# A change to a kernel

A Trainium2 kernel in Tile. Each change is traced through the code before it is run; then its result is given, and at the end why.

## The inputs

From the reference program:

~~~python
kernel_name = 'mk_decoder_postln_d1_seqx_r2_0d2d95'
~~~

The reference program's inputs, by name, type and shape:

~~~text
x: float32 [8, 512, 512]
ctx_1024: float32 [8, 512, 512]
mask_BxS2_bf1: bool [8, 512]
L0_attn_ln_w: float32 [512]
L0_attn_ln_b: float32 [512]
L0_attn_in_proj_w: float32 [512, 2048]
L0_attn_conv_w: float32 [1024, 4]
L0_attn_conv_b: float32 [1024]
L0_attn_x_proj_w: float32 [1024, 64]
L0_attn_dt_proj_w: float32 [32, 1024]
L0_attn_dt_proj_b: float32 [1024]
L0_attn_A_log: float32 [1024, 16]
L0_attn_D_param: float32 [1024]
L0_attn_out_proj_w: float32 [1024, 512]
L0_attn_res_scale: float32 [1]
L0_xattn_Wq: float32 [512, 512]
L0_xattn_bq: float32 [512]
L0_xattn_Wk: float32 [512, 512]
L0_xattn_bk: float32 [512]
L0_xattn_Wv: float32 [512, 512]
L0_xattn_bv: float32 [512]
L0_xattn_Wo: float32 [512, 512]
L0_xattn_bo: float32 [512]
L0_ffn_wg: float32 [32, 512]
L0_ffn_w1: float32 [32, 512, 512]
L0_ffn_w2: float32 [32, 512, 512]
L0_ffn_w3: float32 [32, 512, 512]
L0_ffn_sw1: float32 [512, 512]
L0_ffn_sw2: float32 [512, 512]
L0_ffn_sw3: float32 [512, 512]
~~~

## The kernel

This version passes the check below. Parts that the changes do not touch are left out, as marked.

~~~python
from contextlib import ExitStack
import concourse.bass as bass
import concourse.tile as tile
from concourse import mybir
from concourse.masks import make_identity
F32 = mybir.dt.float32
I32 = mybir.dt.int32
U8 = mybir.dt.uint8
AF = mybir.ActivationFunctionType
ALU = mybir.AluOpType
AX = mybir.AxisListType
PSUM = bass.MemoryType.PSUM
DRAM = bass.MemoryType.DRAM
P = 128
B, S, D = 8, 512, 512
DC = D // P
EPS = 1e-5
LN_EXP = "natural_log_exp_and_others"
DI = 1024
NST = 16
RANK = 32
CC = DI // P
T = 256
NT_ = T // P
NG = 4
HP = P // 2
NPB = 3
NH = 16
HD = 32
SC = S // P
E = 32
K = 4
G = 8
EG = E // G
LG = 4
N = B * S
CAP = int(1.25 * N * K / E)
SLOTS = E * CAP
CJ = CAP // P
HALF = CAP // 2
ROW = D + E + 1
def rsqrt(nc, pool, var, n, name):
# ... lines 43 to 46 left out
    nc.scalar.activation(r, r, AF.Exp, scale=-0.5)
# ... lines 48 to 50 left out
    nc.vector.tensor_scalar(m, m, -0.5, 1.5, ALU.mult, ALU.add)
    o = pool.tile([P, n], F32, tag=f"{name}o")
    nc.vector.tensor_tensor(o, r, m, ALU.mult)
    return o
def layernorm(nc, pool, tiles, outs, name):
    n = len(tiles)
    mv = pool.tile([P, n, 2], F32, tag=f"{name}mv")
    for j, t in enumerate(tiles):
        st = pool.tile([P, 6], F32, tag=f"{name}st")
        nc.vector.bn_stats(st, t)
        nc.vector.bn_aggr(mv[:, j, :], st)
    r = rsqrt(nc, pool, mv[:, :, 1], n, name)
    for j, (t, o) in enumerate(zip(tiles, outs)):
        nc.vector.tensor_scalar(o, t, mv[:, j, 0:1], r[:, j : j + 1], ALU.subtract, ALU.mult)
def layers(ctx, tc, a, x1d, filld, based, xbuf):
    nc = tc.nc
    cp = ctx.enter_context(tc.tile_pool(name="l_const", bufs=1))
    sm = ctx.enter_context(tc.tile_pool(name="l_small", bufs=2))
# ... lines 69 to 75 stand in the diff
    psy = ctx.enter_context(tc.tile_pool(name="l_psy", bufs=1, space=PSUM))
    pss = ctx.enter_context(tc.tile_pool(name="l_pss", bufs=2, space=PSUM))
    pso = ctx.enter_context(tc.tile_pool(name="l_pso", bufs=1, space=PSUM))
    ident = cp.tile([P, P], F32, name="l_ident")
    make_identity(nc, ident)
    twice = cp.tile([P, HP], F32, name="l_twice")
    nc.vector.tensor_tensor(twice, ident[:, 0:HP], ident[:, HP:P], ALU.add)
    def const(name, shape, src):
        t = cp.tile(shape, F32, name=f"l_{name}")
        nc.sync.dma_start(t, src)
# ... lines 86 to 88 left out
    lnw = const("lnw", [P, DC], a["ln_w"])
    lnb = const("lnb", [P, DC], a["ln_b"])
    cw = const("cw", [P, CC, 4], rows(a["conv_w"]))
    cb = const("cb", [P, CC], a["conv_b"])
    w_x = const("w_x", [P, CC, RANK + 2 * NST], rows(a["x_proj_w"]))
    w_dt = const("w_dt", [RANK, DI], a["dt_proj_w"])
    b_dt = const("b_dt", [P, CC], a["dt_proj_b"])
    dpar = const("dpar", [P, CC], a["D_param"])
    rs = const("rs", [P, 1], a["res_scale"].partition_broadcast(P))
    aneg = cp.tile([P, CC, 2, NST // NG, NG // 2], F32, name="l_aneg")
# ... lines 99 to 108 left out
    conv_tail = cp.tile([P, CC, 3], F32, name="l_conv_tail")
    state = cp.tile([P, CC, NST // NG, NG], F32, name="l_state")
    das = [cp.tile([P, NG, T + 1], F32, name=f"l_da{i}") for i in range(2)]
    for da in das:
# ... lines 113 to 117 left out
    bo = const("bo", [P, D], a["bo"].partition_broadcast(P))
# ... lines 119 to 121 left out
    before = cp.tile([P, P], F32, name="l_before")
# ... lines 123 to 139 left out
    first = cp.tile([P, SC, E], F32, name="l_first")
    nc.gpsimd.iota(
        first, pattern=[[0, SC], [CAP, E]], base=-SLOTS, channel_multiplier=0, allow_small_or_imprecise_dtypes=True
    )
    taken = cp.tile([P, SC + 1, E], F32, name="l_taken")
    nc.gpsimd.memset(taken, 0.0)
    qas, kas = [], []
    for i in range(NPB):
        qas.append(cp.tile([P, S], F32, name=f"l_qa{i}"))
        kas.append(cp.tile([P, S], F32, name=f"l_ka{i}"))
        for t in (qas[i], kas[i]):
            for r0 in (HD, 2 * HD + HD):
                nc.gpsimd.memset(t[r0 : r0 + HD], 1.0)
    va = cp.tile([P, SC, NH // 2, 3 * HD], F32, name="l_va")
    nc.gpsimd.memset(va[:, :, :, HD : 2 * HD], 1.0)
    mu8 = p3.tile([P, D], F32, tag="row", name="mu8").bitcast(U8)[0:B, 0:S]
    nc.sync.dma_start(mu8, a["mask"])
    fl = p3.tile([P, D], F32, tag="row", name="fl")
    nc.vector.tensor_copy(fl[0:B, :], mu8)
# ... lines 159 to 165 stand in the diff
    nc.gpsimd.memset(zero, 0.0)
    nc.gpsimd.iota(zero.bitcast(I32)[:, D + E :], pattern=[[0, 1]], base=N, channel_multiplier=1)
    nc.sync.dma_start(based[N : N + P, :], zero[:, 0:D])
    def clear(e):
        nc.sync.dma_start(
            xbuf[e * CAP : (e + 1) * CAP, :].rearrange("(j p) d -> p j d", p=P),
            zero.unsqueeze(1).to_broadcast([P, CJ, ROW]),
        )
    def pieces():
# ... lines 175 to 181 stand in the diff
            order += (outs if i else []) + zs + (xs if i + 1 < n else [])
        order += outs
        got = None
        for src in order + [None]:
            nxt = None
            if src is not None:
                nxt = p2.tile([P, 4 * 2 * P], F32, tag="wm", name="wm").rearrange(
                    "p (c f) -> p c f", c=src.shape[1]
                )
                nc.sync.dma_start(nxt, src)
            if got is not None:
                yield got
            got = nxt
    piece = pieces()
    def load_x(b, t, f):
        f["xt"] = xt = p1.tile([P, NT_, D], F32, tag="xt", name="xt")
        nc.sync.dma_start(xt, a["x"][b, t * T : (t + 1) * T, :].rearrange("(j p) d -> p j d", p=P))
    def norm_x(f):
# ... lines 200 to 218 stand in the diff
        for i in range(2):
            for dc in range(DC):
                nc.tensor.matmul(
                    ps[:, i, :],
                    w[:, dc, i * P : (i + 1) * P],
                    f["xnT"][:, dc, :],
                    start=(dc == 0),
                    stop=(dc == DC - 1),
                )
        return ps
# ... lines 229 to 255 stand in the diff
        tc.keep_in_program_order(nc.scalar.preload_act_table_set(LN_EXP))
    def x_proj(f):
        psd = psm.tile([P, 2, T], F32, tag="mm", name="ps_d")
        for c in range(CC):
# ... lines 260 to 269 stand in the diff
            t = bcp.tile([P, NG // 2, T], F32, tag="bc", name="bc")
            for r in range(2):
                n0 = r0 + r * NG // 2
                nc.sync.dma_start(
                    t[r * HP : (r + 1) * HP], f["scr"][n0 : n0 + NG // 2, :].partition_broadcast(HP)
                )
            got.append(t.unsqueeze(1).to_broadcast([P, 2, NG // 2, T]))
# ... lines 277 to 315 stand in the diff
        else:
# ... lines 317 to 323 stand in the diff
        if t < S // T - 1:
            nc.vector.tensor_copy(last, h[:, :, T : T + 1])
        return h
    def collect(c, g, h, bc, py):
        steps = h.rearrange("p (j m) t -> p j m t", j=2)[:, :, :, 1:]
        nc.vector.tensor_tensor(steps, steps, bc[1], ALU.mult)
        for m in range(NG // 2):
            for j in range(2):
                s = (g, m, c % 2)
                nc.tensor.matmul(
                    py[j * HP : (j + 1) * HP, c % 2, :],
                    twice,
                    h[:, j * 2 + m, 1:],
                    start=(s == (0, 0, 0)),
                    stop=(s == (NST // NG - 1, NG // 2 - 1, 1)),
                )
    def gated(q, f, py):
        xs, zs = f["xs"].pop(q), f["zs"]
        for i in range(2):
            c = 2 * q + i
            nc.vector.scalar_tensor_tensor(
                xs[:, i, :], xs[:, i, :], dpar[:, c : c + 1], py[:, i, :], ALU.mult, ALU.add
# ... lines 346 to 373 stand in the diff
        nc.sync.dma_start(w, rows(a[name]))
    def new(shape, name):
# ... lines 376 to 388 stand in the diff
        nc.vector.tensor_tensor(sc, pl, wide(m1, [E]), ALU.subtract)
        nc.scalar.activation(sc, sc, AF.Exp)
        nc.vector.tensor_reduce(m1, sc, AX.X, ALU.add)
        nc.vector.reciprocal(m1, m1)
        nc.vector.tensor_tensor(sc, sc, wide(m1, [E]), ALU.mult)
        gs = new([G], "g_gs")
        nc.vector.tensor_reduce(gs.unsqueeze(3), sc.rearrange("p j (g e) -> p j g e", g=G), AX.X, ALU.max)
        rank = new([G], "g_rank")
        for j in range(SC):
            other = gs[:, j : j + 1, :].to_broadcast([P, G, G])
            own = gs[:, j, :].unsqueeze(2).to_broadcast([P, G, G])
            eq = gm.tile([P, G, G], F32, tag="g_eq", name="g_eq")
            nc.vector.tensor_tensor(eq, other, own, ALU.is_equal)
            nc.vector.tensor_tensor(eq, eq, lower, ALU.mult)
            gt = gm.tile([P, G, G], F32, tag="g_gt", name="g_gt")
            nc.vector.tensor_tensor(gt, other, own, ALU.is_gt)
            nc.vector.tensor_tensor(gt, gt, eq, ALU.add)
            nc.vector.tensor_reduce(rank[:, j, :].unsqueeze(2), gt, AX.X, ALU.add)
        nc.vector.tensor_scalar(rank, rank, float(LG), None, ALU.is_lt)
        kept = rank.unsqueeze(3).to_broadcast([P, SC, G, EG])
        work = new([E], "g_work")
# ... lines 410 to 413 left out
        picked = []
        w = new([K], "g_w")
        for k in range(K):
# ... lines 417 to 421 left out
            nc.vector.tensor_tensor(oh, oh, early, ALU.mult)
            m2 = new([1], "g_m2")
            nc.vector.tensor_reduce(m2, oh, AX.X, ALU.max)
            nc.vector.tensor_tensor(oh, early, wide(m2, [E]), ALU.is_equal)
            if k < K - 1:
                nc.vector.scalar_tensor_tensor(work, oh, -4.0, work, ALU.mult, ALU.add)
            picked.append(oh)
        ws = new([1], "g_ws")
        nc.vector.tensor_reduce(ws, w, AX.X, ALU.add)
        nc.vector.tensor_scalar(ws, ws, 1e-9, None, ALU.add)
        nc.vector.reciprocal(ws, ws)
        any_ = new([E], "g_any")
        nc.vector.tensor_tensor(any_, picked[0], picked[1], ALU.add)
        nc.vector.tensor_tensor(any_, any_, picked[2], ALU.add)
        nc.vector.tensor_tensor(any_, any_, picked[3], ALU.add)
        nc.vector.tensor_tensor(sc, sc, any_, ALU.mult)
        nc.vector.tensor_tensor(x2t[:, :, D : D + E], sc, wide(ws, [E]), ALU.mult)
# ... lines 439 to 459 stand in the diff
        ds_ = new([K], "g_ds")
        for k in range(K):
            nc.vector.tensor_tensor(picked[k], picked[k], pos, ALU.mult)
            nc.vector.tensor_reduce(ds_[:, :, k : k + 1], picked[k], AX.X, ALU.add)
        dest = gm.tile([P, SC, K], I32, tag="g_dest", name="dest")
        nc.vector.tensor_scalar(dest, ds_, float(SLOTS), None, ALU.add)
        for j in range(SC):
            for k in range(K):
                put = nc.gpsimd.indirect_dma_start(
                    out=xbuf,
                    out_offset=bass.IndirectOffsetOnAxis(ap=dest[:, j, k : k + 1], axis=0),
                    in_=x2t[:, j, :],
                    in_offset=None,
                    bounds_check=SLOTS - 1,
                    oob_is_err=False,
                )
                tc.declare_no_dep(put.ins, group="slots", reason="other slots")
                tc.add_to_no_dep_group("slots", put.ins)
    def units(b):
# ... lines 479 to 485 stand in the diff
            st["cT"] = cT = quad("s2", "cT")
            nc.sync.dma_start(cT, rows(a["ctx"][b]))
            st["mk"] = mk = p1.tile([P, S], U8, tag="mk", name="mk")
# ... lines 489 to 506 stand in the diff
                nc.tensor.matmul(ps, lhs(dc), rhs(dc), start=(dc == 0), stop=(dc == DC - 1))
            return ps
        def values(pc):
            if pc == 0:
# ... lines 511 to 538 stand in the diff
            for j in range(2):
                r0, r1 = (i % 2) * 2 * HD + j * HD, j * 2 * HD
                nc.sync.dma_start(qa[r1 : r1 + HD, :], st["qT"][r0 : r0 + HD, i // 2, :])
                nc.sync.dma_start(ka[r1 : r1 + HD, :], st["kT"][r0 : r0 + HD, i // 2, :])
                nc.sync.dma_start(ka[r1 + HD : r1 + HD + 1, :], filld[b : b + 1, :])
        def maximum(i, lt):
            qa, ka = st[i]
            if lt == 0:
                st["mx", i] = p2.tile([P, SC, 2], F32, tag="mx", name="mx")
            ps = pss.tile([P, 2, S], F32, tag="sc", name="ps_s")
# ... lines 549 to 573 stand in the diff
                if i == 0:
                    st["attT"] = quad("s2", "attT")
            po, eT = st["po"], st.pop(("eT", i, kc))
            for j in range(2):
                nc.tensor.matmul(
                    po[j * 2 * HD : (j + 1) * 2 * HD, :],
                    va[:, kc, i, j * HD : (j + 2) * HD],
                    eT[:, j, :],
                    start=(kc == 0),
                    stop=(kc == SC - 1),
# ... lines 584 to 599 stand in the diff
            nc.scalar.activation(r, total, AF.Ln)
            nc.scalar.activation(r, r, AF.Exp, scale=-1.0)
            nc.vector.tensor_tensor(total, total, r, ALU.mult)
            nc.vector.scalar_tensor_tensor(total, total, -2.0, r, ALU.add, ALU.mult)
            nc.vector.scalar_tensor_tensor(
                attT[:, oc, :], attT[:, oc, :], -1.0, total, ALU.mult, ALU.mult
            )
        def output(lt):
# ... lines 608 to 622 stand in the diff
                st["x2T"] = quad("s4", "x2T")
# ... lines 624 to 630 stand in the diff
                st["hT"] = quad("s3", "hT")
            if name == "sw3" and ic == 0:
# ... lines 633 to 661 stand in the diff
        late = []
        def max_at(m):
            if late:
                add(0.4, negate, late.pop())
            if m < pairs * SC:
                add(0.9, maximum, m // SC, m % SC)
                if m % SC == SC - 1:
                    late.append(m // SC)
        for m in range(ahead):
            max_at(m)
        add(0, load, "sw1")
        for n in range(pairs * SC + 4):
            i, k = n // SC, n % SC
            if k == 0 and i + 2 < pairs:
                add(0, spread, i + 2)
            max_at(n + ahead)
            if i < pairs:
                add(0.9, weigh, i, k)
            if 0 < n <= pairs * SC:
                add(0.9, gather, (n - 1) // SC, (n - 1) % SC)
            if n > 3 and (n - 3) % (2 * SC) == 0:
                add(0, divide, (n - 3) // (2 * SC) - 1)
        add(0, fetch, 0)
# ... lines 685 to 703 stand in the diff
    psb = psm.tile([P, D], F32, tag="mm", name="ps_bo")
    for dc in range(DC):
        nc.vector.tensor_copy(rep[:, dc * P : (dc + 1) * P], bv[:, dc : dc + 1].to_broadcast([P, P]))
        nc.tensor.matmul(
            psb, rep[:, dc * P : (dc + 1) * P], loaded["Wo"][:, dc, :], start=(dc == 0), stop=(dc == DC - 1)
        )
# ... lines 710 to 735 stand in the diff
                if (q, g) != (CC // 2 - 1, NST // NG - 1):
# ... lines 737 to 743 stand in the diff
                    gated(q - 1, f, py)
# ... lines 745 to 795 stand in the diff
    wp = ctx.enter_context(tc.tile_pool(name="e_w", bufs=2))
    p2 = ctx.enter_context(tc.tile_pool(name="e_p2", bufs=2))
    psh = ctx.enter_context(tc.tile_pool(name="e_psh", bufs=4, space=PSUM))
    pst = ctx.enter_context(tc.tile_pool(name="e_pst", bufs=2, space=PSUM))
    pso = ctx.enter_context(tc.tile_pool(name="e_pso", bufs=2, space=PSUM))
    ident = cp.tile([P, P], F32, name="e_ident")
    make_identity(nc, ident)
    def load(e):
        got = []
        xe = p2.tile([P, CJ, ROW], F32, tag="xe", name="xe")
        nc.sync.dma_start(xe, xbuf[e * CAP : (e + 1) * CAP, :].rearrange("(j p) d -> p j d", p=P))
        got.append(xe)
        for n in ("w1", "w3", "w2"):
            w = wp.tile([P, DC, D], F32, tag=n, name=n)
            nc.sync.dma_start(w, a[n][e].rearrange("(c p) f -> p c f", p=P))
            got.append(w)
        return got
    nxt = load(0)
    for e in range(E):
# ... lines 815 to 817 left out
        for j in range(CJ):
            ps = pst.tile([P, D], F32, tag="tr", name="ps_t")
# ... lines 820 to 822 left out
        hT = p2.tile([P, DC, CAP], F32, tag="hT", name="hT")
        for ic in range(DC):
# ... lines 825 to 838 left out
        for j in range(CJ):
            po = pso.tile([P, D], F32, tag="po", name="po")
# ... lines 841 to 854 left out
def finish(ctx, tc, based, out):
    nc = tc.nc
    sm = ctx.enter_context(tc.tile_pool(name="c_small", bufs=4))
    pp = ctx.enter_context(tc.tile_pool(name="c_p", bufs=4))
    tc.keep_in_program_order(nc.scalar.preload_act_table_set(LN_EXP))
    for i in range(B):
        rows = slice(i * S, (i + 1) * S)
        acc = pp.tile([P, SC, D], F32, tag="acc", name="acc")
# ... lines 863 to 866 left out
def program(tc, a, out):
    nc = tc.nc
    with tc.tile_pool(name="dram", bufs=1, space=DRAM) as dram:
        x1d = dram.tile([N, D], F32, name="x1d")
        filld = dram.tile([B, S], F32, name="filld")
        based = dram.tile([N + P, D], F32, name="based")
# ... lines 873 to 880 left out
def kernel(**inputs):
# ... lines 882 to 894 left out
    arrays, args = {}, {}
    for name, v in inputs.items():
# ... lines 897 to 899 left out
        args[short] = nc.dram_tensor(f"in_{short}", v.shape, mybir.dt.from_np(v.dtype), kind="ExternalInput").ap()
# ... lines 901 to 905 left out
~~~

## The check

Each version is built for the chip and then run in the instruction-level simulator with its race detector on. The run must end, and the outputs must be finite and agree with the reference within bounds. A version can fail by a data race, a semaphore race, a deadlock, NaN or inf, wrong values, a read of memory that it has not written, or a refusal by the build. The simulator fills memory that was never written with NaN and refuses most reads of bytes that still belong to an earlier tile. Tile gives a tile its slot at its first write; tiles of one tag take their slots in the order in which the code first writes them, while other ready work may be reordered; a deadlock over slots is found when the kernel is built.

## Change 1, to the kernel above

~~~diff
--- before.py
+++ after.py
@@ -69,7 +69,7 @@
     gm = ctx.enter_context(tc.tile_pool(name="l_gate", bufs=1))
     p1 = ctx.enter_context(tc.tile_pool(name="l_p1", bufs=1))
     p2 = ctx.enter_context(tc.tile_pool(name="l_p2", bufs=2))
-    p3 = ctx.enter_context(tc.tile_pool(name="l_p3", bufs=3))
+    p3 = ctx.enter_context(tc.tile_pool(name="l_p3", bufs=2))
     bcp = ctx.enter_context(tc.tile_pool(name="l_bc", bufs=4))
     dp = ctx.enter_context(tc.tile_pool(name="l_dram", bufs=2, space=DRAM))
     psm = ctx.enter_context(tc.tile_pool(name="l_psm", bufs=2, space=PSUM))
@@ -159,7 +159,7 @@
     nc.vector.tensor_scalar(fl[0:B, :], fl[0:B, :], -1.0, 1e8, ALU.add, ALU.mult)
     nc.sync.dma_start(filld, fl[0:B, :])
     def big(tag, name):
-        return p1.tile([P, SC * ROW], F32, tag=tag, name=name)
+        return p1.tile([P, SC * (ROW if tag == "s1" else D)], F32, tag=tag, name=name)
     def quad(tag, name):
         return big(tag, name)[:, 0 : DC * S].rearrange("p (c t) -> p c t", c=DC)
     zero = big("s3", "zero")[:, 0:ROW]
@@ -175,7 +175,7 @@
         w_in, w_out = rows(a["in_proj_w"]), rows(a["out_proj_w"])
         xs = [w_in[:, :, 2 * q * P : 2 * (q + 1) * P] for q in range(CC // 2)]
         zs = [w_in[:, :, DI + 2 * q * P : DI + 2 * (q + 1) * P] for q in range(CC // 2)]
-        outs = [w_out[:, 2 * q : 2 * q + 2, :] for q in range(CC // 2)]
+        outs = [w_out[:, 2 * q : 2 * q + 2, :] for q in range(CC // 2)] * NT_
         n = B * (S // T)
         order = list(xs)
         for i in range(n):
@@ -200,19 +200,22 @@
         xt = f["xt"]
         xs = [xt[:, j, :] for j in range(NT_)]
         layernorm(nc, sm, xs, xs, "ln1")
-    def flip_x(f):
-        xn = f["xt"]
-        f["xnT"] = xnT = p1.tile([P, DC, T], F32, tag="xnT", name="xnT")
-        f["xs"] = {}
-        for q in range(DC // 2):
-            ps = psm.tile([P, 2, T], F32, tag="mm", name="ps_t")
+    def flip_x(q, f):
+        if q == 0:
+            f["xnT"], f["xs"] = p1.tile([P, DC, T], F32, tag="xnT", name="xnT"), {}
+        xn, xnT = f["xt"], f["xnT"]
+        ps = psm.tile([P, 2, T], F32, tag="mm", name="ps_t")
+        for i in range(2):
+            dc = 2 * q + i
+            for j in range(NT_):
+                nc.tensor.transpose(ps[:, i, j * P : (j + 1) * P], xn[:, j, dc * P : (dc + 1) * P], ident)
+        def scaled():
             for i in range(2):
                 dc = 2 * q + i
-                for j in range(NT_):
-                    nc.tensor.transpose(ps[:, i, j * P : (j + 1) * P], xn[:, j, dc * P : (dc + 1) * P], ident)
                 nc.scalar.activation(
                     xnT[:, dc, :], ps[:, i, :], AF.Identity, bias=lnb[:, dc : dc + 1], scale=lnw[:, dc : dc + 1]
                 )
+        return scaled
     def project(f, name):
         w = next(piece)
         ps = psm.tile([P, 2, T], F32, tag="mm", name=name)
@@ -229,27 +232,35 @@
     def convolve(t, q, f):
         c0 = 2 * q
         ps = project(f, "ps_x")
-        xp = p1.tile([P, 2, T + 3], F32, tag="xp", name="xp")
-        if t == 0:
-            nc.gpsimd.memset(xp[:, :, 0:3], 0.0)
-        else:
-            nc.gpsimd.tensor_copy(xp[:, :, 0:3], conv_tail[:, c0 : c0 + 2, :])
-        nc.scalar.copy(xp[:, :, 3:], ps)
-        if t < S // T - 1:
-            nc.gpsimd.tensor_copy(conv_tail[:, c0 : c0 + 2, :], xp[:, :, T : T + 3])
-        f["xs"][q] = xs = p2.tile([P, 2, T], F32, tag="xs", name="xs", bufs=6)
-        for i in range(2):
-            c = c0 + i
-            acc = xs[:, i, :]
-            nc.scalar.activation(acc, xp[:, i, 0:T], AF.Identity, bias=cb[:, c : c + 1], scale=cw[:, c, 0:1])
-            for k in range(1, 4):
-                nc.vector.scalar_tensor_tensor(
-                    acc, xp[:, i, k : k + T], cw[:, c, k : k + 1], acc, ALU.mult, ALU.add
-                )
+        def first_tap():
+            xp = p1.tile([P, 2, T + 3], F32, tag="xp", name="xp")
+            if t == 0:
+                nc.gpsimd.memset(xp[:, :, 0:3], 0.0)
+            else:
+                nc.gpsimd.tensor_copy(xp[:, :, 0:3], conv_tail[:, c0 : c0 + 2, :])
+            nc.scalar.copy(xp[:, :, 3:], ps)
+            if t < S // T - 1:
+                nc.gpsimd.tensor_copy(conv_tail[:, c0 : c0 + 2, :], xp[:, :, T : T + 3])
+            f["xs"][q] = xs = p2.tile([P, 2, T], F32, tag="xs", name="xs", bufs=6)
+            for i in range(2):
+                c = c0 + i
+                nc.scalar.activation(
+                    xs[:, i, :], xp[:, i, 0:T], AF.Identity, bias=cb[:, c : c + 1], scale=cw[:, c, 0:1]
+                )
+            def other_taps():
+                for i in range(2):
+                    acc = xs[:, i, :]
+                    for k in range(1, 4):
+                        nc.vector.scalar_tensor_tensor(
+                            acc, xp[:, i, k : k + T], cw[:, c0 + i, k : k + 1], acc, ALU.mult, ALU.add
+                        )
+            return other_taps
+        return first_tap
     def gate_x(q, f):
         if q == 0:
             f["zs"] = p1.tile([P, CC, T], F32, tag="zs", name="zs")
-        nc.scalar.copy(f["zs"][:, 2 * q : 2 * q + 2, :], project(f, "ps_z"))
+        ps = project(f, "ps_z")
+        return lambda: nc.scalar.copy(f["zs"][:, 2 * q : 2 * q + 2, :], ps) and None
     def silu(*tiles):
         for v in tiles:
             tc.keep_in_program_order(nc.scalar.activation(v, v, AF.Silu))
@@ -260,10 +271,12 @@
             nc.tensor.matmul(
                 psd[0:64, 0, :], w_x[:, c, :], f["xs"][c // 2][:, c % 2, :], start=(c == 0), stop=(c == CC - 1)
             )
-        f["xd"] = xd = p1.tile([64, T], F32, tag="xd", name="xd")
-        nc.scalar.copy(xd, psd[0:64, 0, :])
-        f["scr"] = scr = dp.tile([2 * NST, T], F32, tag="scr", name="scr")
-        nc.sync.dma_start(scr, xd[RANK : RANK + 2 * NST, :])
+        def spill():
+            f["xd"] = xd = p1.tile([64, T], F32, tag="xd", name="xd")
+            nc.scalar.copy(xd, psd[0:64, 0, :])
+            f["scr"] = scr = dp.tile([2 * NST, T], F32, tag="scr", name="scr")
+            nc.sync.dma_start(scr, xd[RANK : RANK + 2 * NST, :])
+        return spill
     def bcast(f, g):
         got = []
         for r0 in (g * NG, NST + g * NG):
@@ -277,39 +290,43 @@
         return got
     def prepare(q, f):
         ps = psm.tile([P, 2, T], F32, tag="mm", name="ps_dt")
-        u = p1.tile([P, 2, T], F32, tag="u", name="u")
-        dt = p1.tile([P, 2, T], F32, tag="dt", name="dt")
         for i in range(2):
             c = 2 * q + i
             nc.tensor.matmul(
                 ps[:, i, :], w_dt[:, c * P : (c + 1) * P], f["xd"][0:RANK, :], start=True, stop=True
             )
-            nc.scalar.activation(u[:, i, :], ps[:, i, :], AF.Abs, bias=b_dt[:, c : c + 1])
-            nc.scalar.activation(dt[:, i, :], ps[:, i, :], AF.Relu, bias=b_dt[:, c : c + 1])
-        nc.scalar.activation(u, u, AF.Exp, scale=-1.0)
-        l = p1.tile([P, 2, T], F32, tag="l", name="l")
-        nc.scalar.activation(l, u, AF.Ln, bias=1.0)
-        w = dtx = p1.tile([P, 2, T], F32, tag="dtx", name="dtx")
-        nc.scalar.activation(w, u, AF.Identity, bias=1.0)
-        nc.vector.scalar_tensor_tensor(w, w, -1.0, u, ALU.add, ALU.subtract)
-        nc.vector.tensor_tensor(l, l, w, ALU.subtract)
-        nc.vector.tensor_tensor(dt, dt, l, ALU.add)
-        nc.vector.tensor_tensor(dtx, dt, f["xs"][q], ALU.mult)
-        got = []
-        for src in (dt, dtx):
-            to = p2.tile([P, 2, 2, T], F32, tag=f"both{len(got)}", name="both")
-            for r in range(2):
-                for j in range(2):
-                    nc.sync.dma_start(to[r * HP : (r + 1) * HP, :, j, :], src[j * HP : (j + 1) * HP])
-            got.append(to)
-        return got
-    def scan(t, c, g, ready, bc, da):
-        i = c % 2
-        dt, dtx = ready
-        last = state[:, c, g].unsqueeze(2)
+        def exponentials():
+            u = p1.tile([P, 2, T], F32, tag="u", name="u")
+            dt = p1.tile([P, 2, T], F32, tag="dt", name="dt")
+            for i in range(2):
+                c = 2 * q + i
+                nc.scalar.activation(u[:, i, :], ps[:, i, :], AF.Abs, bias=b_dt[:, c : c + 1])
+                nc.scalar.activation(dt[:, i, :], ps[:, i, :], AF.Relu, bias=b_dt[:, c : c + 1])
+            nc.scalar.activation(u, u, AF.Exp, scale=-1.0)
+            l = p1.tile([P, 2, T], F32, tag="l", name="l")
+            nc.scalar.activation(l, u, AF.Ln, bias=1.0)
+            w = dtx = p1.tile([P, 2, T], F32, tag="dtx", name="dtx")
+            nc.scalar.activation(w, u, AF.Identity, bias=1.0)
+            def both():
+                nc.vector.scalar_tensor_tensor(w, w, -1.0, u, ALU.add, ALU.subtract)
+                nc.vector.tensor_tensor(l, l, w, ALU.subtract)
+                nc.vector.tensor_tensor(dt, dt, l, ALU.add)
+                nc.vector.tensor_tensor(dtx, dt, f["xs"][q], ALU.mult)
+                f["ready", q] = []
+                for src in (dt, dtx):
+                    to = p2.tile([P, 2, 2, T], F32, tag=f"both{len(f['ready', q])}", name="both")
+                    for r in range(2):
+                        for j in range(2):
+                            nc.sync.dma_start(to[r * HP : (r + 1) * HP, :, j, :], src[j * HP : (j + 1) * HP])
+                    f["ready", q].append(to)
+            return both
+        return exponentials
+    def decays(c, g, dt, da):
         for n in range(NG):
             j, m = n // 2, n % 2
-            nc.scalar.activation(da[:, n, 1:], dt[:, i, j, :], AF.Exp, scale=aneg[:, c, j, g, m : m + 1])
+            nc.scalar.activation(da[:, n, 1:], dt[:, c % 2, j, :], AF.Exp, scale=aneg[:, c, j, g, m : m + 1])
+    def scan(t, c, g, dtx, bc, da):
+        last = state[:, c, g].unsqueeze(2)
         h = p3.tile([P, NG, T + 1], F32, tag="h", name="h", bufs=4)
         if t == 0:
             nc.gpsimd.memset(h[:, :, 0:1], 0.0)
@@ -317,7 +334,7 @@
             nc.gpsimd.tensor_copy(h[:, :, 0:1], last)
         steps = h.rearrange("p (j m) t -> p j m t", j=2)[:, :, :, 1:]
         nc.vector.tensor_tensor(
-            steps, dtx[:, i].unsqueeze(2).to_broadcast([P, 2, NG // 2, T]), bc[0], ALU.mult
+            steps, dtx[:, c % 2].unsqueeze(2).to_broadcast([P, 2, NG // 2, T]), bc[0], ALU.mult
         )
         flat = h.rearrange("p n t -> p (n t)")
         nc.vector.tensor_tensor_scan(flat, da.rearrange("p n t -> p (n t)"), flat, 0.0, ALU.mult, ALU.add)
@@ -346,28 +363,30 @@
             )
         pair = slice(2 * q, 2 * q + 2)
         nc.vector.tensor_tensor(zs[:, pair, :], zs[:, pair, :], xs, ALU.mult)
-    def back(b, t, f):
-        yg = f["zs"]
-        o = p1.tile([P, NT_, D], F32, tag="xt", name="o")
-        outs = [o[:, j, :] for j in range(NT_)]
-        pos = [psm.tile([P, D], F32, tag="mm", name="po") for j in range(NT_)]
+    def back(j, b, t, f):
+        if j == 0:
+            f["o"] = p1.tile([P, NT_, D], F32, tag="xt", name="o")
+        yg, o = f["zs"], f["o"]
+        ps = psm.tile([P, D], F32, tag="mm", name="po")
         for q in range(CC // 2):
             w = next(piece)
-            for j in range(NT_):
-                for i in range(2):
-                    c = 2 * q + i
-                    nc.tensor.matmul(
-                        pos[j], yg[:, c, j * P : (j + 1) * P], w[:, i, :], start=(c == 0), stop=(c == CC - 1)
-                    )
-        for j in range(NT_):
-            x = p3.tile([P, D], F32, tag="row", name="xj")
-            nc.sync.dma_start(x, a["x"][b, t * T + j * P : t * T + (j + 1) * P, :])
-            nc.scalar.mul(x, x, 2.0)
-            nc.vector.scalar_tensor_tensor(outs[j], pos[j], rs, x, ALU.mult, ALU.add)
-        layernorm(nc, sm, outs, outs, "ln2")
-        for j in range(NT_):
-            r0 = b * S + t * T + j * P
-            nc.sync.dma_start(x1d[r0 : r0 + P, :], outs[j])
+            for i in range(2):
+                c = 2 * q + i
+                nc.tensor.matmul(
+                    ps, yg[:, c, j * P : (j + 1) * P], w[:, i, :], start=(c == 0), stop=(c == CC - 1)
+                )
+        x = p3.tile([P, D], F32, tag="xj", name="xj", bufs=1)
+        nc.sync.dma_start(x, a["x"][b, t * T + j * P : t * T + (j + 1) * P, :])
+        nc.scalar.mul(x, x, 2.0)
+        def norm():
+            nc.vector.scalar_tensor_tensor(o[:, j, :], ps, rs, x, ALU.mult, ALU.add)
+            if j < NT_ - 1:
+                return
+            outs = [o[:, i, :] for i in range(NT_)]
+            layernorm(nc, sm, outs, outs, "ln2")
+            r0 = b * S + t * T
+            nc.sync.dma_start(x1d[r0 : r0 + T, :].rearrange("(j p) d -> p j d", p=P), o)
+        return norm
     loaded = {}
     def load(name):
         loaded[name] = w = p2.tile([P, DC, D], F32, tag="wa", name="wa")
@@ -376,13 +395,15 @@
         return gm.tile([P, SC, *shape], F32, tag=name, name=name)
     def wide(t, shape):
         return t.to_broadcast([P, SC, *shape])
-    def pick(b, x2t, x2T):
+    def pick(b, x2t, x2T, st):
         pl = psm.tile([P, SC, E], F32, tag="mm", name="ps_l")
         for j in range(SC):
             for dc in range(DC):
                 nc.tensor.matmul(
                     pl[:, j, :], x2T[:, dc, j * P : (j + 1) * P], wg[:, dc, :], start=(dc == 0), stop=(dc == DC - 1)
                 )
+        return lambda: choose(b, x2t, pl, st)
+    def choose(b, x2t, pl, st):
         m1 = new([1], "g_m1")
         nc.vector.tensor_reduce(m1, pl, AX.X, ALU.max)
         sc = new([E], "g_sc")
@@ -439,21 +460,23 @@
         nc.gpsimd.iota(
             x2t.bitcast(I32)[:, :, D + E :], pattern=[[P, SC], [0, 1]], base=b * S, channel_multiplier=1
         )
-        return picked, any_
+        st["picked"] = picked, any_
     def place(x2t, picked, any_):
         flat = any_.rearrange("p j e -> p (j e)")
-        pb = psm.tile([P, SC * E], F32, tag="mm", name="ps_b")
+        pbn = psm.tile([P, 2, SC * E], F32, tag="mm", name="ps_b")
+        pb, pn = pbn[:, 0, :], pbn[:, 1, :]
         nc.tensor.matmul(pb, before, flat, start=True, stop=True)
-        pn = psm.tile([P, SC * E], F32, tag="mm", name="ps_n")
         nc.tensor.matmul(pn, ones, flat, start=True, stop=True)
+        return lambda: scatter(x2t, picked, pb, pn)
+    def scatter(x2t, picked, pb, pn):
         for j in range(SC):
             nc.vector.tensor_tensor(taken[:, j + 1, :], taken[:, j, :], pn[:, j * E : (j + 1) * E], ALU.add)
-        pos = new([E], "g_pos")
+        pos = new([E], "g_sc")
         nc.vector.tensor_tensor(
             pos, pb.rearrange("p (j e) -> p j e", j=SC), taken[:, 0:SC, :], ALU.add
         )
         nc.vector.tensor_copy(taken[:, 0, :], taken[:, SC, :])
-        fits = new([E], "g_fits")
+        fits = new([E], "g_work")
         nc.vector.tensor_scalar(fits, pos, float(CAP), None, ALU.is_lt)
         nc.vector.tensor_tensor(pos, pos, first, ALU.add)
         nc.vector.tensor_tensor(pos, pos, fits, ALU.mult)
@@ -479,7 +502,7 @@
         st = {}
         todo = []
         def unit(weight):
-            return lambda fn: todo.append((weight, fn))
+            return lambda fn: todo.append((weight, fn, False))
         @unit(0)
         def _():
             load("Wv")
@@ -489,18 +512,16 @@
             nc.sync.dma_start(mk, a["mask"][b : b + 1, :].to_broadcast([P, S]))
             st["x1T"] = quad("s1", "x1T")
         def fetch(j):
-            st["xr"] = xr = p3.tile([P, D], F32, tag="row", name="xr")
+            st["xr", j] = xr = p2.tile([P, D], F32, tag="xr", name="xr")
             nc.sync.dma_start(xr, x1d[b * S + j * P : b * S + (j + 1) * P, :])
         def flip(j):
-            if j == 0:
-                fetch(0)
-            xr = st["xr"]
+            xr = st.pop(("xr", j))
             if j + 1 < SC:
                 fetch(j + 1)
             ps = psm.tile([P, DC, P], F32, tag="mm", name="ps_tr")
             for dc in range(DC):
                 nc.tensor.transpose(ps[:, dc, :], xr[:, dc * P : (dc + 1) * P], ident)
-            nc.scalar.copy(st["x1T"][:, :, j * P : (j + 1) * P], ps)
+            return lambda: nc.scalar.copy(st["x1T"][:, :, j * P : (j + 1) * P], ps) and None
         def dense(lhs, rhs):
             ps = psm.tile([P, S], F32, tag="mm", name="ps_p")
             for dc in range(DC):
@@ -511,28 +532,28 @@
                 load("Wk")
             w, cT = loaded["Wv"], st["cT"]
             ps = dense(lambda dc: cT[:, dc, pc * P : (pc + 1) * P], lambda dc: w[:, dc, :])
-            nc.scalar.copy(
+            return lambda: nc.scalar.copy(
                 va[:, pc].rearrange("p i (j d) -> p i j d", d=HD)[:, :, 0:3:2, :],
                 ps.rearrange("p (i j d) -> p i j d", j=2, d=HD),
-            )
+            ) and None
         def keys(oc):
             if oc == 0:
                 load("Wq")
                 st["kT"] = quad("s4", "kT")
             w, cT = loaded["Wk"], st["cT"]
             ps = dense(lambda dc: w[:, dc, oc * P : (oc + 1) * P], lambda dc: cT[:, dc, :])
-            nc.vector.scalar_tensor_tensor(
+            return lambda: nc.vector.scalar_tensor_tensor(
                 st["kT"][:, oc, :], ps, bk[:, oc : oc + 1], st["mk"], ALU.add, ALU.mult
-            )
+            ) and None
         def queries(oc):
             if oc == 0:
                 load("Wo")
                 st["qT"] = quad("s3", "qT")
             w, x1T = loaded["Wq"], st["x1T"]
             ps = dense(lambda dc: w[:, dc, oc * P : (oc + 1) * P], lambda dc: x1T[:, dc, :])
-            nc.scalar.activation(
+            return lambda: nc.scalar.activation(
                 st["qT"][:, oc, :], ps, AF.Identity, bias=bq[:, oc : oc + 1], scale=HD**-0.5
-            )
+            ) and None
         def spread(i):
             n = (b * NH // 2 + i) % NPB
             st[i] = qa, ka = qas[n], kas[n]
@@ -549,25 +570,30 @@
             for j in range(2):
                 r = slice(j * 2 * HD, j * 2 * HD + HD + 1)
                 nc.tensor.matmul(ps[:, j, :], qa[r, lt * P : (lt + 1) * P], ka[r, :], start=True, stop=True)
-            nc.vector.tensor_reduce(st["mx", i][:, lt, :].unsqueeze(2), ps, AX.X, ALU.max)
+            mx = st["mx", i]
+            return lambda: nc.vector.tensor_reduce(mx[:, lt, :].unsqueeze(2), ps, AX.X, ALU.max) and None
         def negate(i):
             mx = st.pop(("mx", i))
             pm = psm.tile([P, S], F32, tag="mm", name="ps_m")
             for lt in range(SC):
                 nc.tensor.transpose(pm[0:2, lt * P : (lt + 1) * P], mx[:, lt, :], ident)
-            nm = p3.tile([P, D], F32, tag="row", name="nm")
-            nc.scalar.mul(nm[0:2, :], pm[0:2, :], -1.0)
-            for j in range(2):
-                r0 = j * 2 * HD + HD + 1
-                nc.sync.dma_start(st[i][0][r0 : r0 + 1, :], nm[j : j + 1, :])
+            def put():
+                nm = p3.tile([P, D], F32, tag="row", name="nm")
+                nc.scalar.mul(nm[0:2, :], pm[0:2, :], -1.0)
+                for j in range(2):
+                    r0 = j * 2 * HD + HD + 1
+                    nc.sync.dma_start(st[i][0][r0 : r0 + 1, :], nm[j : j + 1, :])
+            return put
         def weigh(i, kc):
             qa, ka = st[i]
             ps = pss.tile([P, 2, S], F32, tag="sc", name="ps_t")
             for j in range(2):
                 r = slice(j * 2 * HD, j * 2 * HD + HD + 2)
                 nc.tensor.matmul(ps[:, j, :], ka[r, kc * P : (kc + 1) * P], qa[r, :], start=True, stop=True)
-            st["eT", i, kc] = eT = p2.tile([P, 2, S], F32, tag="eT", name="eT")
-            nc.scalar.activation(eT, ps, AF.Exp)
+            def exponentials():
+                st["eT", i, kc] = eT = p2.tile([P, 2, S], F32, tag="eT", name="eT")
+                nc.scalar.activation(eT, ps, AF.Exp)
+            return exponentials
         def gather(i, kc):
             if kc == 0:
                 st["po"] = pso.tile([P, S], F32, tag="po", name="po")
@@ -584,16 +610,18 @@
                 )
             if kc < SC - 1:
                 return
-            raw = p3.tile([P, D], F32, tag="row", name="raw")
-            nc.scalar.copy(raw, po)
-            if i % 2 == 0:
-                st["total"] = p1.tile([P, S], F32, tag="total", name="total")
-            attT, total, oc = st["attT"], st["total"], i // 2
-            for j in range(2):
-                r0, r1 = (0, HD) if j == 0 else (3 * HD, 2 * HD)
-                to = slice((i % 2) * 2 * HD + j * HD, (i % 2) * 2 * HD + (j + 1) * HD)
-                nc.sync.dma_start(attT[to, oc, :], raw[r0 : r0 + HD, :])
-                nc.sync.dma_start(total[to, :], raw[r1 : r1 + HD, :])
+            def split():
+                raw = p3.tile([P, D], F32, tag="row", name="raw")
+                nc.scalar.copy(raw, po)
+                if i % 2 == 0:
+                    st["total"] = p1.tile([P, S], F32, tag="total", name="total")
+                attT, total, oc = st["attT"], st["total"], i // 2
+                for j in range(2):
+                    r0, r1 = (0, HD) if j == 0 else (3 * HD, 2 * HD)
+                    to = slice((i % 2) * 2 * HD + j * HD, (i % 2) * 2 * HD + (j + 1) * HD)
+                    nc.sync.dma_start(attT[to, oc, :], raw[r0 : r0 + HD, :])
+                    nc.sync.dma_start(total[to, :], raw[r1 : r1 + HD, :])
+            return split
         def divide(oc):
             attT, total = st["attT"], st["total"]
             r = p3.tile([P, D], F32, tag="row", name="r")
@@ -608,15 +636,17 @@
             if lt == 0:
                 st["x2t"] = big("s1", "x2t").rearrange("p (j r) -> p j r", j=SC)
                 st["x2"] = [st["x2t"][:, j, 0:D] for j in range(SC)]
-            xr = st["xr"]
+            xr = st.pop(("xr", lt))
             if lt + 1 < SC:
                 fetch(lt + 1)
             w, attT = loaded["Wo"], st["attT"]
             pp = dense(lambda dc: attT[:, dc, lt * P : (lt + 1) * P], lambda dc: w[:, dc, :])
-            nc.vector.tensor_tensor(xr, pp, xr, ALU.add)
-            nc.vector.tensor_tensor(st["x2"][lt], xr, bo, ALU.add)
-            if lt == SC - 1:
-                layernorm(nc, sm, st["x2"], st["x2"], "ln3")
+            def add_up():
+                nc.vector.tensor_tensor(xr, pp, xr, ALU.add)
+                nc.vector.tensor_tensor(st["x2"][lt], xr, bo, ALU.add)
+                if lt == SC - 1:
+                    layernorm(nc, sm, st["x2"], st["x2"], "ln3")
+            return add_up
         def flip2(j):
             if j == 0:
                 load("sw3")
@@ -624,7 +654,7 @@
             ps = psm.tile([P, DC, P], F32, tag="mm", name="ps_tr")
             for dc in range(DC):
                 nc.tensor.transpose(ps[:, dc, :], st["x2"][j][:, dc * P : (dc + 1) * P], ident)
-            nc.scalar.copy(st["x2T"][:, :, j * P : (j + 1) * P], ps)
+            return lambda: nc.scalar.copy(st["x2T"][:, :, j * P : (j + 1) * P], ps) and None
         def hidden(name, ic):
             x2T = st["x2T"]
             if name == "sw1" and ic == 0:
@@ -633,29 +663,35 @@
                 load("sw2")
             w, hT = loaded[name], st["hT"]
             ps = dense(lambda dc: w[:, dc, ic * P : (ic + 1) * P], lambda dc: x2T[:, dc, :])
-            if name == "sw3":
-                nc.vector.tensor_tensor(hT[:, ic, :], hT[:, ic, :], ps, ALU.mult)
-                return
-            nc.scalar.copy(hT[:, ic, :], ps)
-            if ic == DC - 1:
-                silu(hT)
+            def use():
+                if name == "sw3":
+                    nc.vector.tensor_tensor(hT[:, ic, :], hT[:, ic, :], ps, ALU.mult)
+                    return
+                nc.scalar.copy(hT[:, ic, :], ps)
+                if ic == DC - 1:
+                    silu(hT)
+            return use
         def shared(j):
             w, hT = loaded["sw2"], st["hT"]
             pz = dense(lambda dc: hT[:, dc, j * P : (j + 1) * P], lambda dc: w[:, dc, :])
-            z = p3.tile([P, D], F32, tag="row", name="z")
-            nc.vector.tensor_tensor(z, pz, st["x2"][j], ALU.add)
-            r0 = b * S + j * P
-            nc.sync.dma_start(based[r0 : r0 + P, :], z)
-        def add(weight, fn, *args):
-            todo.append((weight, lambda: fn(*args)))
-        for j in range(SC):
-            add(0.5, flip, j)
+            def out():
+                z = p3.tile([P, D], F32, tag="row", name="z")
+                nc.vector.tensor_tensor(z, pz, st["x2"][j], ALU.add)
+                r0 = b * S + j * P
+                nc.sync.dma_start(based[r0 : r0 + P, :], z)
+            return out
+        def add(weight, fn, *args, dry=False):
+            todo.append((weight, lambda: fn(*args), dry))
         for j in range(SC):
             add(3.4, values, j)
         for j in range(DC):
             add(3.4, keys, j)
+            if j == 2:
+                add(0, fetch, 0)
+        for j in range(SC):
+            add(0.5, flip, j)
         for j in range(DC):
-            add(3.4, queries, j)
+            add(3.4, queries, j, dry=(j == 0))
         add(0, spread, 0)
         add(0, spread, 1)
         pairs, ahead = NH // 2, SC + 2
@@ -685,19 +721,17 @@
         for lt in range(SC):
             add(3.4, output, lt)
         for j in range(SC):
-            add(0.5, flip2, j)
-        def first_gate():
-            st["picked"] = pick(b, st["x2t"], st["x2T"])
+            add(0.5, flip2, j, dry=(j == 0))
         for ic in range(DC):
-            add(3.4, hidden, "sw1", ic)
+            add(3.4, hidden, "sw1", ic, dry=(ic == 0))
             if ic == 0:
-                add(1.5, first_gate)
+                add(1.5, lambda: pick(b, st["x2t"], st["x2T"], st))
         for ic in range(DC):
             add(3.4, hidden, "sw3", ic)
             if ic == (2 if b == B - 1 else 3):
                 add(0.5, lambda: place(st["x2t"], *st["picked"]))
         for j in range(SC):
-            add(3.4, shared, j)
+            add(3.4, shared, j, dry=(j == 0))
         return todo
     load("Wo")
     rep = p3.tile([P, D], F32, tag="row", name="rep")
@@ -710,26 +744,46 @@
     nc.vector.tensor_tensor(bo, bo, psb, ALU.add)
     chunks = [(b, t) for b in range(B) for t in range(S // T)]
     steps = [(q, g, i) for q in range(CC // 2) for g in range(NST // NG) for i in range(2)]
+    left = []
+    def settle():
+        got = [part() for part in left]
+        left[:] = [x for x in got if x]
+    def dry():
+        while left:
+            settle()
+    def do(fn, *args, first=False):
+        if first:
+            dry()
+        rest = fn(*args)
+        settle()
+        if rest:
+            left.append(rest)
+    def work(k):
+        front = 6.9 if k in (1, 2) else 3.4 if 3 <= k < 7 or k in (12, 15, 18, 21, 24) else 1.0 if k in (11, 26) else 0.0
+        return 1.2 + front
     f = {}
     load_x(0, 0, f)
     norm_x(f)
-    flip_x(f)
+    for q in range(DC // 2):
+        do(flip_x, q, f)
     for q in range(CC // 2):
-        convolve(0, q, f)
+        do(convolve, 0, q, f, first=(q == 0))
+    dry()
     silu(*f["xs"].values())
-    x_proj(f)
-    bc, ready, n = bcast(f, 0), prepare(0, f), 0
+    do(x_proj, f)
+    dry()
+    do(prepare, 0, f)
+    dry()
+    bc, n = bcast(f, 0), 0
+    decays(0, 0, f["ready", 0][0], das[0])
     old, side = None, []
-    def work(k):
-        front = 13.7 if k == 1 else 3.4 if 2 <= k < 6 or k in (11, 14, 17, 20, 25) else 1.0 if k == 10 else 0.0
-        return 1.2 + front
     for i, (b, t) in enumerate(chunks):
         nf = {}
         after = chunks[i + 1] if i + 1 < len(chunks) else None
         if t == 0 and b:
             side, spent = units(b - 1), 0.0
             own = [work(k) for k in range(len(steps))] * 2
-            whole = sum(own) + sum(w for w, _ in side)
+            whole = sum(own) + sum(x[0] for x in side)
         py = None
         for k, (q, g, ci) in enumerate(steps):
             if ci == 0:
@@ -737,7 +791,10 @@
                     bcn = bcast(f, (g + 1) % (NST // NG))
                 else:
                     bcn = bcast(nf, 0) if after else None
-            h = scan(t, 2 * q + ci, g, ready, bc, das[n % 2])
+            if k + 1 < len(steps) or after:
+                nq, ng, ni = steps[(k + 1) % len(steps)]
+                decays(2 * nq + ni, ng, (f if k + 1 < len(steps) else nf)["ready", nq][0], das[(n + 1) % 2])
+            h = scan(t, 2 * q + ci, g, f["ready", q][1], bc, das[n % 2])
             n += 1
             if k % 8 == 0:
                 if k:
@@ -745,51 +802,57 @@
                 elif old:
                     gated(CC // 2 - 1, old[2], old[3])
                 py = psy.tile([P, 2, T], F32, tag="py", name="py")
+            if k in (1, 2) and old:
+                do(back, k - 1, *old[:3])
+            if 3 <= k < 7:
+                do(gate_x, k - 3, f)
+            if k == 7:
+                dry()
+                silu(f["zs"])
+            if k % 8 == 2:
+                if q + 1 < CC // 2:
+                    do(prepare, q + 1, f)
+                elif after:
+                    do(prepare, 0, nf)
+            if after:
+                if k == 5:
+                    load_x(*after, nf)
+                if k == 9:
+                    norm_x(nf)
+                if k == 11:
+                    for j in range(DC // 2):
+                        do(flip_x, j, nf)
+                if k in (12, 15, 18, 21):
+                    do(convolve, after[1], (k - 12) // 3, nf, first=(k == 12))
+                if k == 23:
+                    dry()
+                    silu(*nf["xs"].values())
+                if k == 24:
+                    do(x_proj, nf)
+            if side and (k >= 5 or t):
+                at = t * len(steps) + k + 1
+                while side and spent + sum(own[:at]) <= whole * at / len(own):
+                    w, fn, alone = side.pop(0)
+                    spent += w
+                    do(fn, first=alone)
+            settle()
             collect(2 * q + ci, g, h, bc, py)
             if ci == 1:
                 bc = bcn
-            if k % 8 == 4:
-                if q + 1 < CC // 2:
-                    nxt_ready = prepare(q + 1, f)
-                elif after:
-                    nxt_ready = prepare(0, nf)
-            if k % 8 == 7:
-                ready = nxt_ready
-            if k == 1 and old:
-                back(*old[:3])
-            if 2 <= k < 6:
-                gate_x(k - 2, f)
-            if k == 6:
-                silu(f["zs"])
-            if after:
-                if k == 6:
-                    load_x(*after, nf)
-                if k == 8:
-                    norm_x(nf)
-                if k == 10:
-                    flip_x(nf)
-                if k in (11, 14, 17, 20):
-                    convolve(after[1], (k - 11) // 3, nf)
-                if k == 24:
-                    silu(*nf["xs"].values())
-                if k == 25:
-                    x_proj(nf)
-            if side and (k >= 4 or t):
-                at = t * len(steps) + k + 1
-                while side and spent + sum(own[:at]) <= whole * at / len(own):
-                    w, fn = side.pop(0)
-                    spent += w
-                    fn()
             if i < 2 and k % 2:
                 clear(i * E // 2 + k // 2)
         while t and side:
-            side.pop(0)[1]()
+            _, fn, alone = side.pop(0)
+            do(fn, first=alone)
         old = (b, t, f, py)
         f = nf
     gated(CC // 2 - 1, old[2], old[3])
-    back(*old[:3])
-    for _, fn in units(B - 1):
-        fn()
+    for j in range(NT_):
+        do(back, j, *old[:3])
+    dry()
+    for _, fn, alone in units(B - 1):
+        do(fn, first=alone)
+    dry()
 def experts(ctx, tc, a, xbuf, based):
     nc = tc.nc
     cp = ctx.enter_context(tc.tile_pool(name="e_const", bufs=1))
~~~

### Trace

1. The hunks, in the diff's order:
   - `p3` goes from bufs=3 to 2, which changes tag `row`; `h` keeps its own bufs=4.
   - `big` is `SC*ROW` wide only for `s1`, and `SC*D` otherwise.
   - `outs` is repeated `NT_` = 2 times.
   - `flip_x`, `convolve`, `gate_x`, `x_proj` and `prepare` return closures that do the PSUM reads.
   - `decays` is split from `scan` and runs one step ahead in `das[(n+1)%2]`.
   - `back` handles one j per call, with `xj` at bufs=1 and one `mm` bank.
   - `pick`/`choose` and `place`/`scatter` are split. `pbn` holds both products, and `g_pos`/`g_fits` become `g_sc`/`g_work`.
   - `fetch` uses a new `p2` tag `xr`, keyed by j.
   - `values`, `keys`, `queries`, `flip`, `maximum`, `negate`, `weigh`, `gather`, `output`, `flip2`, `hidden` and `shared` return closures.
   - `todo` entries gain a `dry` flag and the unit order changes.
   - `left`, `settle`, `dry` and `do` are added, and the main loop is rescheduled.

2. Space. Net change per partition: `row` -2048, `xj` +2048, `xr` +4096, `s2`..`s4` -3*544 = -1632, `g_pos` and `g_fits` -1024. The sum is +1440 bytes. The large printed pools come to about 63.5 kB (`p1`), 65.6 kB (`p2`), 22.7 kB (`p3`) and 8.2 kB (`bcp`), with constants near 46 kB and gate tiles near 5 kB. That is near 212 kB against about 208 KiB (usable in the Trainium skill's SBUF page). Several constant tiles are in left-out lines, so the total cannot be closed to the byte. A small risk of refusal stays open.

3. Views of the smaller tiles. `zero` takes 545 of 2048 columns and `quad` takes exactly 2048. `x2t` on `s1` needs 4*545 = 2180 and has 2180. These fit.

4. Weight stream. Chunk i consumes 8 `outs` pieces (two `back` calls of 4), 4 `zs` at k=3..6, and 4 `xs` at k=12,15,18,21. The generator orders `outs`, `zs`, `xs`, with `outs` doubled. The tail also takes 8. The orders match.

5. Can the two `mm` slots deadlock? `do` runs `rest = fn(*args)`, then `settle()`. Call N+1 writes its bank while N is unread, then N's reader is emitted. Call N+2 reuses N's bank after that reader. Two slots suffice. `pn` and `pb` share a bank, and the second `start=True` clears bits and not data. `pb` is already complete, so its values stay (PSUM page of the Trainium skill).

6. `decays` ahead. At n it writes `das[(n+1)%2]`, last read by scan n-1, already emitted. `prepare(q+1)` at k%8==2 leaves its first closure to that step's settles and `both` to the next step's at the latest. The first user of `f["ready", q+1]` is `decays` at k%8==7. For `nf`: `x_proj` at 24, `spill` by the end of 24, `prepare` at 26, use at 31. All are set in time.

7. `xr` with two slots. `output(1)` issues `fetch(2)` before `add_up` of 0 is emitted, so its first write waits for xr0. `add_up` of 0 needs nothing behind the fetch, so the wait resolves by reordering. The tail's `xj` at bufs=1 has the same shape: `norm` for j=0 depends on nothing of xj1. No cycle appears.

8. Which units read what a pending closure writes? `do` calls `fn` before `settle`, so a unit directly behind a producer needs `dry=True`.
   - `queries` 0 reads all of x1T: dry.
   - `spread(0)` and `spread(1)` read `[:, 0, :]` of qT and kT, settled several calls earlier.
   - `flip2` 0, `sw1` 0 and `shared` 0 are dry.
   - `gather(n-1)` follows `weigh(n)`, before which the exponentials of n-1 are settled.
   - `place` follows `pick` by many units.
   - `negate` carries no flag, so its neighbours need tracing.

9. `max_at` by hand, with `ahead = SC + 2` = 6. For m=0..3 it adds `maximum(0,0)` .. `maximum(0,3)`, and at m=3 runs `late.append(0)`. For m=4 it first executes `add(0.4, negate, late.pop())`, with the default `dry=False`. In this prelude no `weigh` or `gather` lies between, so `todo` has `maximum(0,3)` immediately followed by `negate(0)`.

10. Executing that pair.
   - `do(maximum, 0, 3)` emits the score matmuls, settles the closure of `maximum(0,2)`, and appends the closure `nc.vector.tensor_reduce(mx[:, lt, :].unsqueeze(2), ps, AX.X, ALU.max)` for lt=3.
   - `do(negate, 0)` has first=False. It calls `negate(0)` at once, whose loop `for lt in range(SC)` emits `nc.tensor.transpose(pm[0:2, lt*P:(lt+1)*P], mx[:, lt, :], ident)` for lt=0,1,2,3. Only afterwards does `settle()` emit the reduce that writes `mx[:, 3, :]`.

   Tile builds dependencies from the traced order, so the lt=3 transpose has no producer. The later reduce becomes a write after the read, and Tile orders it behind the transpose. Before the change the reduce was emitted inside `maximum`, so the read followed it.

11. Can something settle in between? In the interleaved loop, a step boundary between the two side units would run the step-end `settle()` and hide the fault. That depends on weights. In the tail, `for _, fn, alone in units(B - 1): do(fn, first=alone)` has no settle besides those in `do`. So for batch 7 the pair is always back to back, and the fault is certain there whatever happened in the earlier seven.

12. What does the transpose find? `st["mx", 0]` is a fresh `p2` tile `[P, SC, 2]`; its columns 0..2 are written and column 3 is not. On a first use of the slot it is memory never written (NaN fill). On a reused slot those bytes belong to an earlier `mx` tile. Neither case gives this column's maxima.

13. The steady state for contrast. At trip n, `max_at(n + 6)` adds `negate` when the previous `maximum` was added in trip n-1, followed by `weigh` and, from n=1 on, `gather`. For pair 1, m=7 is added in trip 1 and `negate(1)` in trip 2, with `weigh(0,1)` and `gather(0,0)` between. The reduce is settled there, so only pair 0 of a batch is hit.

14. Weighing. SBUF space is close to the limit but cannot be shown to overflow. The slot waits on `xr` and `xj` resolve. The `negate(0)` read of `mx[:, 3, :]` ahead of its only writer is certain in the tail batch and possible earlier. No race is expected, since Tile orders the late write behind the read. The forecast is a refused read of unwritten bytes, or of bytes owned by an older tile, at that transpose.

Verdict before the run: it reads memory that it has not written, or goes out of bounds (chance of passing: 4 in 100).

### Result

The version read memory that it had not written, or went out of bounds.

~~~text
RuntimeError: Attempt to read data for sbuf tensor total_4247 (id: 605) accessed memory that's potentially conflicting with
  - total_3970 (line 617, 
~~~

## Trying a fix

The message, cut after "line 617", says that a read of `total_4247` met bytes still held by `total_3970`. Line 617 is the one-slot `total` tile in `split`. `gather(7, 3)` is added at n=32; trips 33 and 34 add nothing, and trip 35 adds `divide(3)`. Making `split` a closure sets the fault off: `do(divide, 3)` calls `divide` before `settle()`, so partitions 64 to 127 of `total`, and of `attT[:, 3, :]`, are read before pair 7's copies are emitted. Earlier divides follow at n=11, 19 and 27, long after their splits. A repair can drain `left` before this divide; its `dry` flag does so. The same slip stands at `maximum(0, 3)` and `negate(0)`, step 9, at m=SC, hidden if a step end falls between them.

~~~diff
--- before.py
+++ after.py
@@ -699,5 +699,5 @@
         def max_at(m):
             if late:
-                add(0.4, negate, late.pop())
+                add(0.4, negate, late.pop(), dry=(m == SC))
             if m < pairs * SC:
                 add(0.9, maximum, m // SC, m % SC)
@@ -717,5 +717,5 @@
                 add(0.9, gather, (n - 1) // SC, (n - 1) % SC)
             if n > 3 and (n - 3) % (2 * SC) == 0:
-                add(0, divide, (n - 3) // (2 * SC) - 1)
+                add(0, divide, (n - 3) // (2 * SC) - 1, dry=(n > pairs * SC))
         add(0, fetch, 0)
         for lt in range(SC):
~~~

Draining first emits the copies of pair 7 before `divide(3)` and the reduce of column 3 before `negate(0)`, so both reads follow their writers in every batch, the tail included. The drain adds no tile and only emits pending PSUM readers sooner, so two `mm` slots still suffice. The other unit boundaries, retraced, hold. What remains is a fault the first one hid, in left-out lines; a pass is likelier. Chance of passing: 82 in 100.

The patched version passed the check.

The patch cures the fault: the copies of pair 7 are now traced before `divide(3)`. It passed in the simulator and was not run on a chip. At `divide(3)` in each batch, and at `negate(0)` in the tail, it gives up the one-call delay of the pending closure. The `negate` hunk puts writer before reader, but its need for the pass is not proven. No further place shows in the printed lines.

## Why change 1 failed

The rule, from the code and the check's text: a reader must be traced after its writer. Before the change these lines were safe because `gather` emitted the DMAs itself. In the tail nothing but `do` settles, so there the fault is certain.

By the code a chip would be harmed too: half the rows would use stale totals, and the late DMAs would then overwrite `attT` undivided (not run).

The trace in hindsight. Right outcome, wrong cause: the trace chose `negate(0)`; the message names `total`.

Step 8 is false by omission: "`negate` carries no flag, so its neighbours need tracing" singles out one unit, but `divide` has no flag either and is never examined. Its "`gather(n-1)` follows `weigh(n)`" fails at n=32, where i=8 and no `weigh` is queued; that gather is still safe, because the `do` of `gather(7, 2)` settles the exponentials it needs.

The order in steps 9 and 10 and the tail claim in step 11 hold by the code, but no run shows the `mx[:, 3, :]` read refused. In batches 0 to 6 the printed weights put a step end between the two units, at k=18 of the first chunk: `spent` is 45.5 before `maximum(0, 3)` and 46.4 after it, against an allowance of about 45.6. `gather(7, 3)` and `divide(3)` fall in one step there: 131.5 and 132.4 against about 135.5. So `divide(3)` is the read that faults in those batches, and step 14's forecast "at that transpose" is false. The patched version reorders both pairs, so its pass does not settle the point.

The result settles the space doubt of step 2: the build succeeded.

To carry over. When PSUM evacuations become closures emitted one call late, list for every unit which closures are still pending when it is called (a two-stage closure stays for two settles), including the last trips where guards such as `if i < pairs` stop queuing the units that used to lie between writer and reader.
